# A change to a kernel

A Trainium2 kernel in raw Bass. Each change is traced through the code before it is run; then its result is given, and at the end why.

## The inputs

From the reference program:

~~~python
kernel_name = 'mk_dlrm_tower_d1_rec_r8_d8b130'
~~~

The reference program's inputs, by name, type and shape:

~~~text
dense_ctx: float32 [1024, 16]
ids: int32 [1024, 24]
tbl_0: float32 [125000, 16]
tbl_1: float32 [1250, 16]
tbl_2: float32 [1000, 16]
tbl_3: float32 [1000, 16]
tbl_4: float32 [1000, 16]
tbl_5: float32 [125000, 16]
tbl_6: float32 [12500, 16]
tbl_7: float32 [1250, 16]
tbl_8: float32 [1250, 16]
tbl_9: float32 [1000, 16]
tbl_10: float32 [125000, 16]
tbl_11: float32 [12500, 16]
tbl_12: float32 [125000, 16]
tbl_13: float32 [1000, 16]
tbl_14: float32 [12500, 16]
tbl_15: float32 [1000, 16]
tbl_16: float32 [1250, 16]
tbl_17: float32 [1000, 16]
tbl_18: float32 [125000, 16]
tbl_19: float32 [1250, 16]
tbl_20: float32 [1000, 16]
tbl_21: float32 [1000, 16]
tbl_22: float32 [1250, 16]
tbl_23: float32 [1250, 16]
W_top1: float32 [208, 512]
b_top1: float32 [512]
W_top2: float32 [512, 256]
b_top2: float32 [256]
W_top3: float32 [256, 1]
L0_rec_W0: float32 [576, 64]
L0_rec_W1: float32 [1536, 64]
L0_rec_W2: float32 [1536, 64]
~~~

## The kernel

This version passes the check below.

~~~python
from contextlib import ExitStack
import concourse.bass as bass
from concourse import mybir
F32 = mybir.dt.float32
ALU = mybir.AluOpType
ACT = mybir.ActivationFunctionType
AX = mybir.AxisListType
BATCH, F, D, H, DENSE = 1024, 24, 16, 64, 16
M1, M2 = 512, 256
TILE_ROWS = 128
TILES = BATCH // TILE_ROWS
UNITS = 2 * TILES
COLS = TILE_ROWS * D // 2
HALF = COLS // 2
RB = 8
KB = HALF // 128
FR, HR = 8, 16
NI, NJ = F // FR, H // HR
NP2 = NI * NJ
J3 = F // 2 + 1
ROWS_Q = KB * RB
NHALF = 2
LOADED = [slice(0, 64), slice(64, 128), slice(0, 128)]
ZR = 5
BEFORE = 2
SLOT = [("x2", n) for n in range(BEFORE)] + [("x1", i) for i in range(NI)] + \
       [("x2", n) for n in range(BEFORE, NP2)]
LAST_SLOT = [s for s in SLOT if s[0] == "x2"]
X0_STORES = 16 * (NI + 1)
PER_SLOT = len(SLOT)
POS = {s: n for n, s in enumerate(SLOT)}
assert PER_SLOT % ZR == 0
def made(u, what):
    return NI + PER_SLOT * u + POS[what] + 1
def cin_tower(nc, dense_t, ids, tables, w0a, w0b, w1, w2, wt1, bt1, wt2, bt2, wt3, ident, mask, out):
    x0_dram = nc.dram_tensor("x0_scratch", [TILES, 2, F + FR, COLS], F32, kind="Internal").ap()
    ctx = ExitStack()
    with ctx:
        def sb(name, shape, dt=F32):
            return ctx.enter_context(nc.sbuf_tensor(name, shape, dt))
        def bank(name):
            return ctx.enter_context(nc.psum_tensor(name, [128, 512], F32))
        def sem(name):
            return ctx.enter_context(nc.semaphore(name))
        ids_sb = sb("ids_sb", [128, TILES * F], mybir.dt.int32)
        ids_tile = sb("ids_tile", [128, F], mybir.dt.int32)
        id_sb = sb("id_sb", [128, 128])
        mask_sb = sb("mask_sb", [128, RB])
        w0_sb = sb("w0_sb", [128, NI, H])
        w0m_sb = sb("w0m_sb", [128, NI, H])
        w0s_sb = sb("w0s_sb", [128, NI, H])
        w1_sb = sb("w1_sb", [128, NP2, H])
        w2_sb = sb("w2_sb", [128, F // 2, H])
        wt1a_sb = sb("wt1a_sb", [H + DENSE, M1])
        wt1b_sb = sb("wt1b_sb", [2 * H, M1])
        wt2_sb = sb("wt2_sb", [128, M1 // 128, M2])
        wt3_sb = sb("wt3_sb", [128, M2 // 128])
        bt1_sb = sb("bt1_sb", [128, M1 // 128])
        bt2_sb = sb("bt2_sb", [128, M2 // 128])
        x0_rows = sb("x0_rows", [128, F * D])
        x0_cols = sb("x0_cols", [128, NI, TILE_ROWS])
        x0_blocks = sb("x0_blocks", [F, COLS])
        A = [[sb(f"A{e}{i}", [128, COLS]) for i in range(NI)] for e in range(2)]
        B = [[sb(f"B{e}{j}", [128, COLS]) for j in range(NJ)] for e in range(2)]
        C = [sb(f"C{i}", [128, COLS]) for i in range(NI)]
        Z = [sb(f"Z{r}", [128, COLS]) for r in range(ZR)]
        x0_unit = [sb(f"x0_unit{e}", [F, COLS]) for e in range(2)]
        x1_sb = sb("x1_sb", [128, HALF])
        x2_sb = sb("x2_sb", [128, HALF])
        x2_rows = sb("x2_rows", [128, KB, 128])
        x0_diag = [sb(f"x0_diag{e}", [128, 2 * KB, 2, J3, RB]) for e in range(2)]
        G = sb("G", [128, J3, BATCH])
        z1_q = sb("z1_q", [128, BATCH // 2])
        z1_dense = sb("z1_dense", [H + DENSE, BATCH])
        z23 = sb("z23", [128, BATCH])
        h1 = [[A[e][i] for e in range(2) for i in range(NI)][m] for m in range(M1 // 128)]
        h2 = [B[0][m] for m in range(M2 // 128)]
        y_sb = B[1][0][0:1, :]
        ps_x2 = [bank(f"ps_x2{e}") for e in range(2)]
        ps_x1 = bank("ps_x1")
        ps_x2r = bank("ps_x2r")
        ps_x0r = bank("ps_x0r")
        ps_g = [bank(f"ps_g{q}") for q in range(2)]
        ps_x0 = bank("ps_x0")
        ids_in = sem("ids_in")
        gathered = sem("gathered")
        ident_in, mask_in, w0_in, w1_in, tower_in = (sem(n) for n in (
            "ident_in", "mask_in", "w0_in", "w1_in", "tower_in"))
        A_in = [[sem(f"A_in{e}{i}") for i in range(NI)] for e in range(2)]
        B_in = [[sem(f"B_in{e}{j}") for j in range(NJ)] for e in range(2)]
        C_in = [sem(f"C_in{i}") for i in range(NI)]
        x0_unit_in = [sem(f"x0_unit_in{e}") for e in range(2)]
        x0_stored, y_stored = sem("x0_stored"), sem("y_stored")
        ids_ready = sem("ids_ready")
        gathers_begun, x0_turns_begun = sem("gathers_begun"), sem("x0_turns_begun")
        x0_turned = sem("x0_turned")
        z_used = sem("z_used")
        x2_turned, x0r_turned = sem("x2_turned"), sem("x0r_turned")
        g_summed = sem("g_summed")
        z3_summed, h1_summed, h2_summed, y_summed = (sem(n) for n in (
            "z3_summed", "h1_summed", "h2_summed", "y_summed"))
        x0_copied, x1_copied, x2_copied, x2r_copied = (sem(n) for n in (
            "x0_copied", "x1_copied", "x2_copied", "x2r_copied"))
        blocks_ready, diag_ready, g_copied = sem("blocks_ready"), sem("diag_ready"), sem("g_copied")
        A_ready = sem("A_ready")
        z_ready2, h1_ready, h2_ready, y_ready = (sem(n) for n in (
            "z_ready2", "h1_ready", "h2_ready", "y_ready"))
        z_ready = sem("z_ready")
        z1_ready = sem("z1_ready")
        w0_ready = sem("w0_ready")
        diag_fixed = sem("diag_fixed")
        def after(engine, semaphore, count):
            if not isinstance(count, int) or count > 0:
                engine.wait_ge(semaphore, count)
        block = ctx.enter_context(nc.Block())
        @block.gpsimd
        def _(pool):
            pool.dma_start(ids_sb[:, :], ids).then_inc(ids_in, 16)
            pool.wait_ge(ids_in, 16)
            def gather(t):
                if not isinstance(t, int):
                    pool.wait_ge(x0_turned, t)
                pool.tensor_copy(ids_tile[:, :], ids_sb[:, bass.ds(t * F, F)]).then_inc(ids_ready, 1)
                pool.wait_ge(ids_ready, t + 1)
                pool.sem_inc(gathers_begun, 1)
                for f in range(F):
                    pool.indirect_dma_start(
                        out=x0_rows[:, f * D:(f + 1) * D], out_offset=None, in_=tables[f],
                        in_offset=bass.IndirectOffsetOnAxis(ap=ids_tile[:, f:f + 1], axis=0),
                    ).then_inc(gathered, 16)
            gather(0)
            with pool.Fori(1, TILES) as t:
                gather(t)
        @block.sync
        def _(sp):
            sp.dma_start(id_sb[:, :], ident).then_inc(ident_in, 16)
            sp.dma_start(w0_sb[:, :, :], w0a).then_inc(w0_in, 16)
            sp.dma_start(w0m_sb[:, :, :], w0b).then_inc(w0_in, 16)
            sp.dma_start(mask_sb[:, :], mask).then_inc(mask_in, 16)
            sp.dma_start(w1_sb[:, :, :], w1).then_inc(w1_in, 16)
            def load_a(t, e, i):
                src = x0_dram[bass.ds(t, 1), e, FR * i:FR * (i + 1), :]
                p = LOADED[i]
                sp.dma_start(A[e][i][p, :], src.to_broadcast([(p.stop - p.start) // FR, FR, COLS]))\
                    .then_inc(A_in[e][i], 16)
            def load_c(t, e, i):
                src = x0_dram[bass.ds(t, 1), e, FR * i:FR * i + HR, :].rearrange("t f c -> (t f) c")
                sp.dma_start(C[i][:, :], src.unsqueeze(1).to_broadcast([HR, FR, COLS])).then_inc(C_in[i], 16)
            def load_b(u, e):
                sp.wait_ge(x1_copied, u + 1)
                for j in range(NJ):
                    for q in range(2):
                        src = x1_sb[H * q + HR * j:H * q + HR * (j + 1), :].unsqueeze(1)
                        sp.dma_start(B[e][j][:, HALF * q:HALF * (q + 1)], src.to_broadcast([HR, FR, HALF]))\
                            .then_inc(B_in[e][j], 16)
            def load_x0_unit(t, e):
                src = x0_dram[bass.ds(t, 1), e, 0:F, :].rearrange("t f c -> (t f) c")
                sp.dma_start(x0_unit[e][:, :], src).then_inc(x0_unit_in[e], 16)
            sp.wait_ge(x0_stored, X0_STORES)
            for i in range(NI):
                load_a(0, 0, i)
                load_c(0, 0, i)
            for i in range(NI):
                load_a(0, 1, i)
            load_x0_unit(0, 0)
            load_x0_unit(0, 1)
            load_b(0, 0)
            for i in range(NI):
                sp.wait_ge(z_ready, i + 1)
                load_c(0, 1, i)
            for dst, src in ((w2_sb[:, :, :], w2), (wt1a_sb[:, :], wt1[0]), (wt1b_sb[:, :], wt1[1]),
                             (wt2_sb[:, :, :], wt2), (wt3_sb[:, :], wt3), (bt1_sb[:, :], bt1),
                             (bt2_sb[:, :], bt2), (z1_dense[H:H + DENSE, :], dense_t)):
                sp.dma_start(dst, src).then_inc(tower_in, 16)
            with sp.Fori(1, TILES) as t:
                for e in range(2):
                    u = 2 * t + e
                    if e == 0:
                        sp.wait_ge(x0_stored, X0_STORES * (t + 1))
                    for i in range(NI):
                        sp.wait_ge(z_ready, made(u - 2, ("x1", i)))
                        load_c(t, e, i)
                    load_b(u - 1, 1 - e)
                    sp.wait_ge(z_ready, made(u - 2, ("x2", NJ - 1)))
                    load_a(t, e, 0)
                    sp.wait_ge(blocks_ready, u - 1)
                    load_x0_unit(t, e)
                    sp.wait_ge(z_ready, made(u - 2, ("x2", 2 * NJ - 1)))
                    load_a(t, e, 1)
                    sp.wait_ge(z_ready, made(u - 2, ("x2", 3 * NJ - 1)))
                    load_a(t, e, 2)
            load_b(UNITS - 1, 1)
            sp.wait_ge(y_ready, 2)
            sp.dma_start(out, y_sb).then_inc(y_stored, 16)
            sp.wait_ge(y_stored, 16)
        @block.vector
        def _(dve):
            dve.wait_ge(mask_in, 16)
            for e in range(2):
                for k in range(2 * KB):
                    nc.vector.tensor_copy(x0_diag[e][:, k, 0, J3 - 1, :], mask_sb[:, :])
                last = nc.vector.memset(x0_diag[e][:, :, 1, J3 - 1, :], 0.0)
            last.then_inc(diag_fixed, 1)
            dve.wait_ge(w0_in, 32)
            nc.vector.tensor_tensor(w0s_sb[:, :, :], w0_sb[:, :, :], w0m_sb[:, :, :], ALU.add)\
                .then_inc(w0_ready, 1)
            def by_d(x):
                return x[:, :].rearrange("p (d q b) -> p q d b", d=D, q=2)
            def by_q(x):
                return x[:, :].rearrange("p (q d b) -> p q d b", d=D, q=2)
            def product(s):
                after(dve, z_used, s - ZR + 1)
            def cross1(u, t, e, i, s, r):
                if i < NHALF:
                    dve.wait_ge(A_ready, NHALF * u + i + 1)
                else:
                    dve.wait_ge(A_in[e][i], 16 * (t + 1))
                dve.wait_ge(C_in[i], 16 * (u + 1))
                product(s)
                nc.vector.tensor_tensor(by_q(Z[r]), by_d(A[e][i]), by_d(C[i]), ALU.mult)\
                    .then_inc(z_ready, 1)
            def cross2(t, e, n, s, r):
                i, j = n // NJ, n % NJ
                if i == 0:
                    dve.wait_ge(B_in[e][j], 32 * (t + 1))
                product(s)
                nc.vector.tensor_tensor(by_q(Z[r]), by_d(A[e][i]), by_q(B[e][j]), ALU.mult)\
                    .then_inc(z_ready, 1)
            def sum_x1(u):
                dve.wait_ge(x1_copied, u + 1)
                nc.vector.tensor_reduce(
                    z1_q[:, bass.ds(u * ROWS_Q, ROWS_Q)],
                    x1_sb[:, :].rearrange("p (d b) -> p b d", d=D), AX.X, ALU.add)\
                    .then_inc(z1_ready, 1)
            def slot(t, e, order):
                u = 2 * t + e
                for pos, (kind, n) in enumerate(order):
                    s = NI + PER_SLOT * u + pos
                    r = (NI + pos) % ZR
                    if kind == "x1":
                        cross1(u + 1, t + e, 1 - e, n, s, r)
                    else:
                        cross2(t, e, n, s, r)
                    if pos == 10 and order is SLOT:
                        sum_x1(u + 1)
            for i in range(NI):
                cross1(0, 0, 0, i, i, i)
            sum_x1(0)
            slot(0, 0, SLOT)
            slot(0, 1, SLOT)
            with dve.Fori(1, TILES - 1) as t:
                slot(t, 0, SLOT)
                slot(t, 1, SLOT)
            slot(TILES - 1, 0, SLOT)
            slot(TILES - 1, 1, LAST_SLOT)
        def mm(out, lhsT, rhs, start=True, stop=True):
            return nc.tensor.matmul(out, lhsT, rhs, start=start, stop=stop)
        @block.tensor
        def _(pe):
            def turn_x0(t):
                pe.wait_ge(gathered, 16 * F * (t + 1))
                after(pe, x0_copied, t)
                for i in range(NI):
                    last = nc.tensor.transpose(ps_x0[:, 128 * i:128 * (i + 1)],
                                               x0_rows[:, 128 * i:128 * (i + 1)], id_sb[:, :])
                last.then_inc(x0_turned, 1)
            def cross1(u, i, s, r):
                if i == 0:
                    after(pe, x1_copied, u)
                pe.wait_ge(z_ready, s + 1)
                for q in range(2):
                    m = mm(ps_x1[H * q:H * (q + 1), :], w0s_sb[:, i, :], Z[r][:, HALF * q:HALF * (q + 1)],
                           i == 0, i == NI - 1)
                m.then_inc(z_used, 1)
            def cross2(u, e, n, s, r):
                if n == 0:
                    after(pe, x2_copied, u - 1)
                pe.wait_ge(z_ready, s + 1)
                for q in range(2):
                    m = mm(ps_x2[e][H * q:H * (q + 1), :], w1_sb[:, n, :], Z[r][:, HALF * q:HALF * (q + 1)],
                           n == 0, n == NP2 - 1)
                m.then_inc(z_used, 1)
            def turn_x2(u):
                pe.wait_ge(x2_copied, u + 1)
                after(pe, x2r_copied, u)
                for k in range(KB):
                    last = nc.tensor.transpose(ps_x2r[:, 128 * k:128 * (k + 1)],
                                               x2_sb[:, 128 * k:128 * (k + 1)], id_sb[:, :])
                last.then_inc(x2_turned, 1)
            def turn_x0_blocks(u):
                pe.wait_ge(blocks_ready, u + 1)
                after(pe, diag_ready, u)
                pe.sem_inc(x0_turns_begun, 1)
                for k in range(2 * KB):
                    last = nc.tensor.transpose(ps_x0r[:, F * k:F * (k + 1)],
                                               x0_blocks[:, 128 * k:128 * (k + 1)], id_sb[0:F, 0:F])
                last.then_inc(x0r_turned, 1)
            def sum_g(u, e, q):
                if q == 0:
                    pe.wait_ge(x2r_copied, u + 1)
                    pe.wait_ge(diag_ready, u + 1)
                if not (isinstance(u, int) and u < 1):
                    pe.wait_ge(g_copied, 2 * u - 1 + q)
                for k in range(KB):
                    for par in range(2):
                        last = mm(ps_g[q][H * par:H * (par + 1), J3 * RB * k:J3 * RB * (k + 1)],
                                  x2_rows[:, k, H * q:H * (q + 1)],
                                  x0_diag[e][:, KB * q + k, par, :, :].rearrange("p j b -> p (j b)"))
                last.then_inc(g_summed, 1)
            def slot(t, e, order, back=True, front=False):
                u = 2 * t + e
                for pos, (kind, n) in enumerate(order):
                    s = NI + PER_SLOT * u + pos
                    r = (NI + pos) % ZR
                    if kind == "x1":
                        cross1(u + 1, n, s, r)
                        continue
                    cross2(u, e, n, s, r)
                    if front and n == (9 if e else 0):
                        turn_x0(t + 1 + e)
                    if back and n == 1:
                        turn_x2(u - 1)
                    if back and n in (3, 4):
                        sum_g(u - 1, 1 - e, n - 3)
                    if n == 5:
                        turn_x0_blocks(u)
            pe.wait_ge(ident_in, 16)
            turn_x0(0)
            pe.wait_ge(w0_ready, 1)
            for i in range(NI):
                cross1(0, i, i, i)
            pe.wait_ge(w1_in, 16)
            slot(0, 0, SLOT, back=False, front=True)
            pe.wait_ge(diag_fixed, 1)
            slot(0, 1, SLOT, front=True)
            with pe.Fori(1, TILES - 2) as t:
                slot(t, 0, SLOT)
                slot(t, 1, SLOT, front=True)
            slot(TILES - 2, 0, SLOT)
            slot(TILES - 2, 1, SLOT)
            slot(TILES - 1, 0, SLOT)
            slot(TILES - 1, 1, LAST_SLOT)
            turn_x2(UNITS - 1)
            for q in range(2):
                sum_g(UNITS - 1, 1, q)
            pe.wait_ge(tower_in, 16 * 8)
            pe.wait_ge(g_copied, 2 * UNITS)
            for j in range(F // 2):
                for half in range(2):
                    last = mm(ps_x1[H * (1 - half):H * (2 - half), :], w2_sb[:, j, :],
                              G[:, j, 512 * half:512 * (half + 1)], j == 0, j == F // 2 - 1)
            last.then_inc(z3_summed, 1)
            pe.wait_ge(z_ready2, 5)
            n = 0
            for half in range(2):
                cols = slice(512 * half, 512 * (half + 1))
                for m in range(M1 // 128):
                    if n >= 2:
                        pe.wait_ge(h1_ready, n - 1)
                    ps = ps_x2[n % 2]
                    mm(ps[:, :], wt1a_sb[:, 128 * m:128 * (m + 1)], z1_dense[:, cols], True, False)
                    mm(ps[:, :], wt1b_sb[:, 128 * m:128 * (m + 1)], z23[:, cols], False, True)\
                        .then_inc(h1_summed, 1)
                    n += 1
            n = 0
            for half in range(2):
                cols = slice(512 * half, 512 * (half + 1))
                pe.wait_ge(h1_ready, (half + 1) * (M1 // 128))
                for m in range(M2 // 128):
                    if n >= 2:
                        pe.wait_ge(h2_ready, n - 1)
                    for k in range(M1 // 128):
                        last = mm(ps_g[n % 2][:, :], wt2_sb[:, k, 128 * m:128 * (m + 1)], h1[k][:, cols],
                                  k == 0, k == M1 // 128 - 1)
                    last.then_inc(h2_summed, 1)
                    n += 1
            for half in range(2):
                cols = slice(512 * half, 512 * (half + 1))
                pe.wait_ge(h2_ready, 2 * (half + 1))
                ps = (ps_x2r, ps_x0r)[half]
                for k in range(M2 // 128):
                    last = mm(ps[0:1, :], wt3_sb[:, k:k + 1], h2[k][:, cols], k == 0, k == M2 // 128 - 1)
                last.then_inc(y_summed, 1)
        @block.scalar
        def _(act):
            def copy_x0(t):
                act.wait_ge(x0_turned, t + 1)
                after(act, x0_stored, X0_STORES * t)
                nc.scalar.copy(x0_cols[:, :, :].rearrange("p i b -> p (i b)"), ps_x0[:, 0:NI * TILE_ROWS])\
                    .then_inc(x0_copied, 1)
            def store_x0(t):
                act.wait_ge(x0_copied, t + 1)
                for i in range(NI + 1):
                    v = x0_dram[bass.ds(t, 1), :, FR * i:FR * (i + 1), :]\
                        .rearrange("t e f (d b) -> (t f d) e b", d=D)
                    src = x0_cols[:, i % NI, :].rearrange("p (e b) -> p e b", e=2)
                    act.dma_start(v, src).then_inc(x0_stored, 16)
            def complete_a(t, e):
                for i in range(NHALF):
                    act.wait_ge(A_in[e][i], 16 * (t + 1))
                    nc.scalar.copy(A[e][i][LOADED[1 - i], :], A[e][i][LOADED[i], :]).then_inc(A_ready, 1)
            def order_x0(u, t, e):
                act.wait_ge(x0_unit_in[e], 16 * (t + 1))
                after(act, x0r_turned, u)
                nc.scalar.copy(x0_blocks[:, :].rearrange("f (k d b) -> f k d b", d=D, b=RB),
                               x0_unit[e][:, :].rearrange("f (d k b) -> f k d b", d=D, b=RB))\
                    .then_inc(blocks_ready, 1)
            def copy_x1(u, t, e):
                act.wait_ge(z_used, NI if isinstance(u, int) and u == 0 else made(u - 1, ("x1", NI - 1)))
                if not (isinstance(u, int) and u < 1):
                    for j in range(NJ):
                        act.wait_ge(B_in[1 - e][j], 32 * (t + e))
                after(act, z1_ready, u)
                nc.scalar.copy(x1_sb[:, :], ps_x1[:, :]).then_inc(x1_copied, 1)
            def copy_x2(u, e, products):
                act.wait_ge(z_used, products)
                after(act, x2_turned, u)
                nc.scalar.copy(x2_sb[:, :].rearrange("p (k d b) -> p k d b", d=D, b=RB),
                               ps_x2[e][:, :].rearrange("p (d k b) -> p k d b", d=D, b=RB)).then_inc(x2_copied, 1)
            def copy_x2_rows(u):
                act.wait_ge(x2_turned, u + 1)
                after(act, g_summed, 2 * u)
                nc.scalar.copy(x2_rows[:, :, :].rearrange("p k n -> p (k n)"), ps_x2r[:, :])\
                    .then_inc(x2r_copied, 1)
            def spread_x0(u, e):
                act.wait_ge(x0r_turned, u + 1)
                after(act, g_summed, 2 * (u - 1))
                for b in range(RB):
                    last = nc.scalar.activation(
                        x0_diag[e][:, :, :, 0:F // 2, b].rearrange("p k a j -> p k j a"),
                        ps_x0r[:, 0:2 * KB * F].rearrange("p (k j a) -> p k j a", k=2 * KB, a=2),
                        ACT.Copy, scale=mask_sb[:, b:b + 1])
                last.then_inc(diag_ready, 1)
            def copy_g(u, q):
                act.wait_ge(g_summed, 2 * u + q + 1)
                nc.scalar.copy(
                    G[:, :, bass.ds(q * (BATCH // 2) + u * ROWS_Q, ROWS_Q)].rearrange("p j (k b) -> p k j b", b=RB),
                    ps_g[q][:, 0:KB * J3 * RB].rearrange("p (k j b) -> p k j b", k=KB, j=J3))\
                    .then_inc(g_copied, 1)
            def slot(t, e, back=True, front=False, ahead=2):
                u = 2 * t + e
                if back:
                    copy_x2(u - 1, 1 - e, made(u - 1, ("x2", NP2 - 1)))
                if e == 0 and front:
                    copy_x0(1)
                    store_x0(1)
                if back:
                    copy_x2_rows(u - 1)
                order_x0(u, t, e)
                if ahead > 0:
                    copy_x1(u + 1, t + e, 1 - e)
                if back:
                    copy_g(u - 1, 0)
                    copy_g(u - 1, 1)
                spread_x0(u, e)
                if e == 1 and front:
                    copy_x0(t + 2)
                if ahead > 1:
                    complete_a(t + 1, e)
                if e == 1 and front:
                    store_x0(t + 2)
            copy_x0(0)
            store_x0(0)
            complete_a(0, 0)
            copy_x1(0, 0, 0)
            complete_a(0, 1)
            act.wait_ge(mask_in, 16)
            slot(0, 0, back=False, front=True)
            slot(0, 1, front=True)
            with act.Fori(1, TILES - 2) as t:
                slot(t, 0)
                slot(t, 1, front=True)
            slot(TILES - 2, 0)
            slot(TILES - 2, 1)
            slot(TILES - 1, 0, ahead=1)
            slot(TILES - 1, 1, ahead=0)
            copy_x2(UNITS - 1, 1, NI + PER_SLOT * UNITS - NI)
            copy_x2_rows(UNITS - 1)
            copy_g(UNITS - 1, 0)
            copy_g(UNITS - 1, 1)
            act.wait_ge(z1_ready, UNITS)
            act.wait_ge(tower_in, 16 * 8)
            act.wait_ge(g_copied, 2 * UNITS)
            for q in range(2):
                nc.scalar.copy(z1_dense[0:H, 512 * q:512 * (q + 1)], z1_q[H * q:H * (q + 1), :])\
                    .then_inc(z_ready2, 1)
            nc.scalar.copy(z23[0:H, :], G[0:H, J3 - 1, :]).then_inc(z_ready2, 1)
            act.wait_ge(z3_summed, 1)
            for half in range(2):
                nc.scalar.copy(z23[H:2 * H, 512 * half:512 * (half + 1)],
                               ps_x1[H * (1 - half):H * (2 - half), :]).then_inc(z_ready2, 1)
            n = 0
            for half in range(2):
                for m in range(M1 // 128):
                    act.wait_ge(h1_summed, n + 1)
                    nc.scalar.activation(h1[m][:, 512 * half:512 * (half + 1)], ps_x2[n % 2][:, :], ACT.Relu,
                                         bias=bt1_sb[:, m:m + 1]).then_inc(h1_ready, 1)
                    n += 1
            n = 0
            for half in range(2):
                for m in range(M2 // 128):
                    act.wait_ge(h2_summed, n + 1)
                    nc.scalar.activation(h2[m][:, 512 * half:512 * (half + 1)], ps_g[n % 2][:, :], ACT.Relu,
                                         bias=bt2_sb[:, m:m + 1]).then_inc(h2_ready, 1)
                    n += 1
            for half in range(2):
                act.wait_ge(y_summed, half + 1)
                nc.scalar.copy(y_sb[:, 512 * half:512 * (half + 1)], (ps_x2r, ps_x0r)[half][0:1, :])\
                    .then_inc(y_ready, 1)
def kernel(**inputs):
    import numpy as np
    import concourse.bacc as bacc
    from concourse import mybir as mb
    from concourse.bass_utils import run_bass_kernel_spmd
    a = {k: np.asarray(v) for k, v in inputs.items()}
    w0 = a["L0_rec_W0"].reshape(F, F, H)
    w0a = np.zeros((HR, FR, NI, H), w0.dtype)
    w0b = np.zeros((HR, FR, NI, H), w0.dtype)
    for i in range(NI):
        for g in range(HR):
            w0a[g, :, i] = w0[FR * i:FR * (i + 1), (FR * i + g) % F]
            if g >= FR:
                w0b[g, :, i] = w0[(FR * i + g) % F, FR * i:FR * (i + 1)]
    w1 = a["L0_rec_W1"].reshape(NI, FR, NJ, HR, H).transpose(3, 1, 0, 2, 4)
    w2 = a["L0_rec_W2"].reshape(F // 2, 128, H).transpose(1, 0, 2)
    wt1 = a["W_top1"]
    arrays = {
        "dense_t": a["dense_ctx"].reshape(TILES, 2, 2, ROWS_Q, DENSE).transpose(4, 2, 0, 1, 3).reshape(DENSE, BATCH),
        "ids": a["ids"].reshape(TILES, 128, F).transpose(1, 0, 2).reshape(128, TILES * F),
        "w0a": w0a.reshape(128, NI, H),
        "w0b": w0b.reshape(128, NI, H),
        "w1": w1.reshape(128, NP2, H),
        "w2": w2,
        "wt1_z1_dense": np.concatenate([wt1[0:H], wt1[3 * H:]], axis=0),
        "wt1_z2_z3": wt1[H:3 * H],
        "bt1": a["b_top1"].reshape(M1 // 128, 128).transpose(1, 0),
        "wt2": a["W_top2"].reshape(M1 // 128, 128, M2).transpose(1, 0, 2),
        "bt2": a["b_top2"].reshape(M2 // 128, 128).transpose(1, 0),
        "wt3": a["W_top3"].reshape(M2 // 128, 128).transpose(1, 0),
        "ident": np.eye(128, dtype=np.float32),
        "mask": np.tile(np.eye(RB, dtype=np.float32), (128 // RB, 1)),
    }
    for f in range(F):
        arrays[f"tbl_{f}"] = a[f"tbl_{f}"]
    nc = bacc.Bacc("TRN2", target_bir_lowering=False, num_devices=1)
    arrays = {k: np.ascontiguousarray(v) for k, v in arrays.items()}
    ap = {k: nc.dram_tensor(k, v.shape, mb.dt.from_np(v.dtype), kind="ExternalInput").ap()
          for k, v in arrays.items()}
    out = nc.dram_tensor("y", (1, BATCH), F32, kind="ExternalOutput").ap()
    cin_tower(nc, ap["dense_t"], ap["ids"], [ap[f"tbl_{f}"] for f in range(F)], ap["w0a"], ap["w0b"],
              ap["w1"], ap["w2"], (ap["wt1_z1_dense"], ap["wt1_z2_z3"]), ap["bt1"], ap["wt2"], ap["bt2"],
              ap["wt3"], ap["ident"], ap["mask"], out)
    y = run_bass_kernel_spmd(nc, [arrays], core_ids=[0]).results[0]["y"]
    return y.reshape(2, TILES, 2, ROWS_Q).transpose(1, 2, 0, 3).reshape(BATCH, 1)
~~~

## The check

Each version is built for the chip and then run in the instruction-level simulator with its race detector on. The run must end, and the outputs must be finite and agree with the reference within bounds. A version can fail by a data race, a semaphore race, a deadlock, NaN or inf, wrong values, a read of memory that it has not written, or a refusal by the build. The simulator fills memory that was never written with NaN and refuses most reads of bytes that still belong to an earlier tile.

## Change 1, to the kernel above

~~~diff
--- before.py
+++ after.py
@@ -10,6 +10,8 @@
 TILE_ROWS = 128
 TILES = BATCH // TILE_ROWS
 UNITS = 2 * TILES
+W = 4
+GROUPS = UNITS // W
 COLS = TILE_ROWS * D // 2
 HALF = COLS // 2
 RB = 8
@@ -19,6 +21,8 @@
 NP2 = NI * NJ
 J3 = F // 2 + 1
 ROWS_Q = KB * RB
+GQ = W * ROWS_Q
+GROWS = 2 * GQ
 NHALF = 2
 LOADED = [slice(0, 64), slice(64, 128), slice(0, 128)]
 ZR = 5
@@ -69,19 +73,21 @@
         x2_sb = sb("x2_sb", [128, HALF])
         x2_rows = sb("x2_rows", [128, KB, 128])
         x0_diag = [sb(f"x0_diag{e}", [128, 2 * KB, 2, J3, RB]) for e in range(2)]
-        G = sb("G", [128, J3, BATCH])
+        G = sb("G", [128, J3, GROWS])
         z1_q = sb("z1_q", [128, BATCH // 2])
-        z1_dense = sb("z1_dense", [H + DENSE, BATCH])
-        z23 = sb("z23", [128, BATCH])
-        h1 = [[A[e][i] for e in range(2) for i in range(NI)][m] for m in range(M1 // 128)]
-        h2 = [B[0][m] for m in range(M2 // 128)]
-        y_sb = B[1][0][0:1, :]
+        dense_sb = sb("dense_sb", [DENSE, BATCH])
+        z1_dense = sb("z1_dense", [H + DENSE, GROWS])
+        z23 = sb("z23", [128, GROWS])
+        h1 = [sb(f"h1_{m}", [128, GROWS]) for m in range(M1 // 128)]
+        h2 = [sb(f"h2_{m}", [128, GROWS]) for m in range(M2 // 128)]
+        y_sb = sb("y_sb", [1, BATCH])
         ps_x2 = [bank(f"ps_x2{e}") for e in range(2)]
         ps_x1 = bank("ps_x1")
         ps_x2r = bank("ps_x2r")
-        ps_x0r = bank("ps_x0r")
         ps_g = [bank(f"ps_g{q}") for q in range(2)]
         ps_x0 = bank("ps_x0")
+        ps_x0r = ps_x0
+        ps_tower = bank("ps_tower")
         ids_in = sem("ids_in")
         gathered = sem("gathered")
         ident_in, mask_in, w0_in, w1_in, tower_in = (sem(n) for n in (
@@ -103,8 +109,8 @@
             "x0_copied", "x1_copied", "x2_copied", "x2r_copied"))
         blocks_ready, diag_ready, g_copied = sem("blocks_ready"), sem("diag_ready"), sem("g_copied")
         A_ready = sem("A_ready")
-        z_ready2, h1_ready, h2_ready, y_ready = (sem(n) for n in (
-            "z_ready2", "h1_ready", "h2_ready", "y_ready"))
+        z12_ready, z3_ready, h1_ready, h2_ready, y_ready = (sem(n) for n in (
+            "z12_ready", "z3_ready", "h1_ready", "h2_ready", "y_ready"))
         z_ready = sem("z_ready")
         z1_ready = sem("z1_ready")
         w0_ready = sem("w0_ready")
@@ -164,13 +170,13 @@
                 load_a(0, 1, i)
             load_x0_unit(0, 0)
             load_x0_unit(0, 1)
-            load_b(0, 0)
             for i in range(NI):
                 sp.wait_ge(z_ready, i + 1)
                 load_c(0, 1, i)
+            load_b(0, 0)
             for dst, src in ((w2_sb[:, :, :], w2), (wt1a_sb[:, :], wt1[0]), (wt1b_sb[:, :], wt1[1]),
                              (wt2_sb[:, :, :], wt2), (wt3_sb[:, :], wt3), (bt1_sb[:, :], bt1),
-                             (bt2_sb[:, :], bt2), (z1_dense[H:H + DENSE, :], dense_t)):
+                             (bt2_sb[:, :], bt2), (dense_sb[:, :], dense_t)):
                 sp.dma_start(dst, src).then_inc(tower_in, 16)
             with sp.Fori(1, TILES) as t:
                 for e in range(2):
@@ -190,8 +196,8 @@
                     sp.wait_ge(z_ready, made(u - 2, ("x2", 3 * NJ - 1)))
                     load_a(t, e, 2)
             load_b(UNITS - 1, 1)
-            sp.wait_ge(y_ready, 2)
-            sp.dma_start(out, y_sb).then_inc(y_stored, 16)
+            sp.wait_ge(y_ready, GROUPS)
+            sp.dma_start(out, y_sb[:, :]).then_inc(y_stored, 16)
             sp.wait_ge(y_stored, 16)
         @block.vector
         def _(dve):
@@ -257,9 +263,10 @@
             return nc.tensor.matmul(out, lhsT, rhs, start=start, stop=stop)
         @block.tensor
         def _(pe):
-            def turn_x0(t):
+            def turn_x0(t, spread):
                 pe.wait_ge(gathered, 16 * F * (t + 1))
                 after(pe, x0_copied, t)
+                after(pe, diag_ready, spread)
                 for i in range(NI):
                     last = nc.tensor.transpose(ps_x0[:, 128 * i:128 * (i + 1)],
                                                x0_rows[:, 128 * i:128 * (i + 1)], id_sb[:, :])
@@ -287,8 +294,9 @@
                     last = nc.tensor.transpose(ps_x2r[:, 128 * k:128 * (k + 1)],
                                                x2_sb[:, 128 * k:128 * (k + 1)], id_sb[:, :])
                 last.then_inc(x2_turned, 1)
-            def turn_x0_blocks(u):
+            def turn_x0_blocks(u, tiles_turned):
                 pe.wait_ge(blocks_ready, u + 1)
+                pe.wait_ge(x0_copied, tiles_turned)
                 after(pe, diag_ready, u)
                 pe.sem_inc(x0_turns_begun, 1)
                 for k in range(2 * KB):
@@ -307,8 +315,53 @@
                                   x2_rows[:, k, H * q:H * (q + 1)],
                                   x0_diag[e][:, KB * q + k, par, :, :].rearrange("p j b -> p (j b)"))
                 last.then_inc(g_summed, 1)
-            def slot(t, e, order, back=True, front=False):
-                u = 2 * t + e
+            def sum_z3(g):
+                pe.wait_ge(g_copied, 2 * W * (g + 1))
+                after(pe, y_ready, g)
+                for j in range(F // 2):
+                    for q in range(2):
+                        last = mm(ps_tower[H * (1 - q):H * (2 - q), 0:GQ], w2_sb[:, j, :],
+                                  G[:, j, GQ * q:GQ * (q + 1)], j == 0, j == F // 2 - 1)
+                last.then_inc(z3_summed, 1)
+            def sum_h1(g, m, banks=(ps_tower,)):
+                if m == 0:
+                    pe.wait_ge(z12_ready, 4 * (g + 1))
+                    pe.wait_ge(z3_ready, 2 * (g + 1))
+                if m >= len(banks):
+                    pe.wait_ge(h1_ready, M1 // 128 * g + m + 1 - len(banks))
+                ps = banks[m % len(banks)][:, 0:GROWS]
+                mm(ps, wt1a_sb[:, 128 * m:128 * (m + 1)], z1_dense[:, :], True, False)
+                mm(ps, wt1b_sb[:, 128 * m:128 * (m + 1)], z23[:, :], False, True).then_inc(h1_summed, 1)
+            def sum_h2(g, m, banks=(ps_tower,)):
+                pe.wait_ge(h1_ready, M1 // 128 * (g + 1))
+                if m >= len(banks):
+                    pe.wait_ge(h2_ready, M2 // 128 * g + m + 1 - len(banks))
+                for k in range(M1 // 128):
+                    last = mm(banks[m % len(banks)][:, 0:GROWS], wt2_sb[:, k, 128 * m:128 * (m + 1)],
+                              h1[k][:, :], k == 0, k == M1 // 128 - 1)
+                last.then_inc(h2_summed, 1)
+            def sum_y(g):
+                pe.wait_ge(h2_ready, M2 // 128 * (g + 1))
+                for k in range(M2 // 128):
+                    last = mm(ps_tower[0:1, 0:GROWS], wt3_sb[:, k:k + 1], h2[k][:, :], k == 0, k == M2 // 128 - 1)
+                last.then_inc(y_summed, 1)
+            def tower(g, w, n):
+                if (w, n) == (0, 7):
+                    sum_z3(g)
+                if w == 1 and n in (2, 5, 8):
+                    sum_h1(g, n // 3)
+                if (w, n) == (2, 2):
+                    sum_h1(g, 3)
+                if (w, n) == (2, 8):
+                    sum_h2(g, 0)
+                if (w, n) == (3, 2):
+                    sum_h2(g, 1)
+                if (w, n) == (3, 7):
+                    sum_y(g)
+            def slot(g, w, order, back=True, front=False, towers=True):
+                t, e = 2 * g + w // 2, w % 2
+                u = W * g + w
+                turned = min(t + 2, TILES) if isinstance(t, int) else t + 2
                 for pos, (kind, n) in enumerate(order):
                     s = NI + PER_SLOT * u + pos
                     r = (NI + pos) % ZR
@@ -316,71 +369,43 @@
                         cross1(u + 1, n, s, r)
                         continue
                     cross2(u, e, n, s, r)
-                    if front and n == (9 if e else 0):
-                        turn_x0(t + 1 + e)
                     if back and n == 1:
                         turn_x2(u - 1)
                     if back and n in (3, 4):
                         sum_g(u - 1, 1 - e, n - 3)
                     if n == 5:
-                        turn_x0_blocks(u)
+                        turn_x0_blocks(u, turned)
+                    if towers:
+                        tower(g - 1, w, n)
+                    if front and e and n == 9:
+                        turn_x0(t + 2, u + 1)
+                    if front and e == 0 and n == 3:
+                        turn_x0(1, 0)
             pe.wait_ge(ident_in, 16)
-            turn_x0(0)
+            turn_x0(0, 0)
             pe.wait_ge(w0_ready, 1)
             for i in range(NI):
                 cross1(0, i, i, i)
             pe.wait_ge(w1_in, 16)
-            slot(0, 0, SLOT, back=False, front=True)
-            pe.wait_ge(diag_fixed, 1)
-            slot(0, 1, SLOT, front=True)
-            with pe.Fori(1, TILES - 2) as t:
-                slot(t, 0, SLOT)
-                slot(t, 1, SLOT, front=True)
-            slot(TILES - 2, 0, SLOT)
-            slot(TILES - 2, 1, SLOT)
-            slot(TILES - 1, 0, SLOT)
-            slot(TILES - 1, 1, LAST_SLOT)
+            for w in range(W):
+                slot(0, w, SLOT, back=w > 0, front=w in (0, 1, 3), towers=False)
+                if w == 0:
+                    pe.wait_ge(diag_fixed, 1)
+            pe.wait_ge(tower_in, 16 * 8)
+            with pe.Fori(1, GROUPS - 1) as g:
+                for w in range(W):
+                    slot(g, w, SLOT, front=w in (1, 3))
+            for w in range(W):
+                slot(GROUPS - 1, w, LAST_SLOT if w == W - 1 else SLOT)
             turn_x2(UNITS - 1)
             for q in range(2):
                 sum_g(UNITS - 1, 1, q)
-            pe.wait_ge(tower_in, 16 * 8)
-            pe.wait_ge(g_copied, 2 * UNITS)
-            for j in range(F // 2):
-                for half in range(2):
-                    last = mm(ps_x1[H * (1 - half):H * (2 - half), :], w2_sb[:, j, :],
-                              G[:, j, 512 * half:512 * (half + 1)], j == 0, j == F // 2 - 1)
-            last.then_inc(z3_summed, 1)
-            pe.wait_ge(z_ready2, 5)
-            n = 0
-            for half in range(2):
-                cols = slice(512 * half, 512 * (half + 1))
-                for m in range(M1 // 128):
-                    if n >= 2:
-                        pe.wait_ge(h1_ready, n - 1)
-                    ps = ps_x2[n % 2]
-                    mm(ps[:, :], wt1a_sb[:, 128 * m:128 * (m + 1)], z1_dense[:, cols], True, False)
-                    mm(ps[:, :], wt1b_sb[:, 128 * m:128 * (m + 1)], z23[:, cols], False, True)\
-                        .then_inc(h1_summed, 1)
-                    n += 1
-            n = 0
-            for half in range(2):
-                cols = slice(512 * half, 512 * (half + 1))
-                pe.wait_ge(h1_ready, (half + 1) * (M1 // 128))
-                for m in range(M2 // 128):
-                    if n >= 2:
-                        pe.wait_ge(h2_ready, n - 1)
-                    for k in range(M1 // 128):
-                        last = mm(ps_g[n % 2][:, :], wt2_sb[:, k, 128 * m:128 * (m + 1)], h1[k][:, cols],
-                                  k == 0, k == M1 // 128 - 1)
-                    last.then_inc(h2_summed, 1)
-                    n += 1
-            for half in range(2):
-                cols = slice(512 * half, 512 * (half + 1))
-                pe.wait_ge(h2_ready, 2 * (half + 1))
-                ps = (ps_x2r, ps_x0r)[half]
-                for k in range(M2 // 128):
-                    last = mm(ps[0:1, :], wt3_sb[:, k:k + 1], h2[k][:, cols], k == 0, k == M2 // 128 - 1)
-                last.then_inc(y_summed, 1)
+            sum_z3(GROUPS - 1)
+            for m in range(M1 // 128):
+                sum_h1(GROUPS - 1, m, (ps_tower, ps_x0))
+            for m in range(M2 // 128):
+                sum_h2(GROUPS - 1, m, (ps_tower, ps_x0))
+            sum_y(GROUPS - 1)
         @block.scalar
         def _(act):
             def copy_x0(t):
@@ -431,28 +456,81 @@
                         ps_x0r[:, 0:2 * KB * F].rearrange("p (k j a) -> p k j a", k=2 * KB, a=2),
                         ACT.Copy, scale=mask_sb[:, b:b + 1])
                 last.then_inc(diag_ready, 1)
-            def copy_g(u, q):
+            def copy_g(u, g, w, q):
                 act.wait_ge(g_summed, 2 * u + q + 1)
+                if w == 0 and q == 0:
+                    after(act, z3_summed, g)
+                    after(act, z12_ready, 4 * g)
+                at = GQ * q + ROWS_Q * w
                 nc.scalar.copy(
-                    G[:, :, bass.ds(q * (BATCH // 2) + u * ROWS_Q, ROWS_Q)].rearrange("p j (k b) -> p k j b", b=RB),
+                    G[:, :, at:at + ROWS_Q].rearrange("p j (k b) -> p k j b", b=RB),
                     ps_g[q][:, 0:KB * J3 * RB].rearrange("p (k j b) -> p k j b", k=KB, j=J3))\
                     .then_inc(g_copied, 1)
-            def slot(t, e, back=True, front=False, ahead=2):
-                u = 2 * t + e
+            def copy_z12(g):
+                act.wait_ge(z1_ready, W * (g + 1))
+                act.wait_ge(g_copied, 2 * W * (g + 1))
+                after(act, h1_summed, M1 // 128 * g)
+                for q in range(2):
+                    nc.scalar.copy(z1_dense[0:H, GQ * q:GQ * (q + 1)],
+                                   z1_q[H * q:H * (q + 1), bass.ds(GQ * g, GQ)]).then_inc(z12_ready, 1)
+                nc.scalar.copy(z1_dense[H:H + DENSE, :], dense_sb[:, bass.ds(GROWS * g, GROWS)])\
+                    .then_inc(z12_ready, 1)
+                nc.scalar.copy(z23[0:H, :], G[0:H, J3 - 1, :]).then_inc(z12_ready, 1)
+            def copy_z3(g):
+                act.wait_ge(z3_summed, g + 1)
+                for q in range(2):
+                    nc.scalar.copy(z23[H:2 * H, GQ * q:GQ * (q + 1)], ps_tower[H * (1 - q):H * (2 - q), 0:GQ])\
+                        .then_inc(z3_ready, 1)
+            def relu_h1(g, m, banks=(ps_tower,)):
+                act.wait_ge(h1_summed, M1 // 128 * g + m + 1)
+                if m == 0:
+                    after(act, h2_summed, M2 // 128 * g)
+                nc.scalar.activation(h1[m][:, :], banks[m % len(banks)][:, 0:GROWS], ACT.Relu, bias=bt1_sb[:, m:m + 1])\
+                    .then_inc(h1_ready, 1)
+            def relu_h2(g, m, banks=(ps_tower,)):
+                act.wait_ge(h2_summed, M2 // 128 * g + m + 1)
+                if m == 0:
+                    after(act, y_summed, g)
+                nc.scalar.activation(h2[m][:, :], banks[m % len(banks)][:, 0:GROWS], ACT.Relu, bias=bt2_sb[:, m:m + 1])\
+                    .then_inc(h2_ready, 1)
+            def copy_y(g):
+                act.wait_ge(y_summed, g + 1)
+                nc.scalar.copy(y_sb[:, bass.ds(GROWS * g, GROWS)], ps_tower[0:1, 0:GROWS]).then_inc(y_ready, 1)
+            def slot(g, w, back=True, front=False, towers=True, ahead=2):
+                t, e = 2 * g + w // 2, w % 2
+                u = W * g + w
                 if back:
                     copy_x2(u - 1, 1 - e, made(u - 1, ("x2", NP2 - 1)))
+                    copy_x2_rows(u - 1)
+                order_x0(u, t, e)
+                if towers and w == 1:
+                    relu_h1(g - 1, 0)
+                if towers and w == 2:
+                    relu_h1(g - 1, 3)
+                if towers and w == 3:
+                    relu_h2(g - 1, 1)
+                if ahead > 0:
+                    copy_x1(u + 1, t + e, 1 - e)
                 if e == 0 and front:
                     copy_x0(1)
                     store_x0(1)
                 if back:
-                    copy_x2_rows(u - 1)
-                order_x0(u, t, e)
-                if ahead > 0:
-                    copy_x1(u + 1, t + e, 1 - e)
-                if back:
-                    copy_g(u - 1, 0)
-                    copy_g(u - 1, 1)
+                    before = (g - 1, W - 1) if w == 0 else (g, w - 1)
+                    copy_g(u - 1, *before, 0)
+                    copy_g(u - 1, *before, 1)
+                if towers and w == 0:
+                    copy_z12(g - 1)
+                if towers and w == 1:
+                    relu_h1(g - 1, 1)
                 spread_x0(u, e)
+                if towers and w == 0:
+                    copy_z3(g - 1)
+                if towers and w == 1:
+                    relu_h1(g - 1, 2)
+                if towers and w == 2:
+                    relu_h2(g - 1, 0)
+                if towers and w == 3:
+                    copy_y(g - 1)
                 if e == 1 and front:
                     copy_x0(t + 2)
                 if ahead > 1:
@@ -465,48 +543,25 @@
             copy_x1(0, 0, 0)
             complete_a(0, 1)
             act.wait_ge(mask_in, 16)
-            slot(0, 0, back=False, front=True)
-            slot(0, 1, front=True)
-            with act.Fori(1, TILES - 2) as t:
-                slot(t, 0)
-                slot(t, 1, front=True)
-            slot(TILES - 2, 0)
-            slot(TILES - 2, 1)
-            slot(TILES - 1, 0, ahead=1)
-            slot(TILES - 1, 1, ahead=0)
-            copy_x2(UNITS - 1, 1, NI + PER_SLOT * UNITS - NI)
+            for w in range(W):
+                slot(0, w, back=w > 0, front=w in (0, 1, 3), towers=False)
+            act.wait_ge(tower_in, 16 * 8)
+            with act.Fori(1, GROUPS - 1) as g:
+                for w in range(W):
+                    slot(g, w, front=w in (1, 3))
+            for w in range(W):
+                slot(GROUPS - 1, w, ahead=min(2, W - 1 - w))
+            copy_x2(UNITS - 1, 1, PER_SLOT * UNITS)
             copy_x2_rows(UNITS - 1)
-            copy_g(UNITS - 1, 0)
-            copy_g(UNITS - 1, 1)
-            act.wait_ge(z1_ready, UNITS)
-            act.wait_ge(tower_in, 16 * 8)
-            act.wait_ge(g_copied, 2 * UNITS)
             for q in range(2):
-                nc.scalar.copy(z1_dense[0:H, 512 * q:512 * (q + 1)], z1_q[H * q:H * (q + 1), :])\
-                    .then_inc(z_ready2, 1)
-            nc.scalar.copy(z23[0:H, :], G[0:H, J3 - 1, :]).then_inc(z_ready2, 1)
-            act.wait_ge(z3_summed, 1)
-            for half in range(2):
-                nc.scalar.copy(z23[H:2 * H, 512 * half:512 * (half + 1)],
-                               ps_x1[H * (1 - half):H * (2 - half), :]).then_inc(z_ready2, 1)
-            n = 0
-            for half in range(2):
-                for m in range(M1 // 128):
-                    act.wait_ge(h1_summed, n + 1)
-                    nc.scalar.activation(h1[m][:, 512 * half:512 * (half + 1)], ps_x2[n % 2][:, :], ACT.Relu,
-                                         bias=bt1_sb[:, m:m + 1]).then_inc(h1_ready, 1)
-                    n += 1
-            n = 0
-            for half in range(2):
-                for m in range(M2 // 128):
-                    act.wait_ge(h2_summed, n + 1)
-                    nc.scalar.activation(h2[m][:, 512 * half:512 * (half + 1)], ps_g[n % 2][:, :], ACT.Relu,
-                                         bias=bt2_sb[:, m:m + 1]).then_inc(h2_ready, 1)
-                    n += 1
-            for half in range(2):
-                act.wait_ge(y_summed, half + 1)
-                nc.scalar.copy(y_sb[:, 512 * half:512 * (half + 1)], (ps_x2r, ps_x0r)[half][0:1, :])\
-                    .then_inc(y_ready, 1)
+                copy_g(UNITS - 1, GROUPS - 1, W - 1, q)
+            copy_z12(GROUPS - 1)
+            copy_z3(GROUPS - 1)
+            for m in range(M1 // 128):
+                relu_h1(GROUPS - 1, m, (ps_tower, ps_x0))
+            for m in range(M2 // 128):
+                relu_h2(GROUPS - 1, m, (ps_tower, ps_x0))
+            copy_y(GROUPS - 1)
 def kernel(**inputs):
     import numpy as np
     import concourse.bacc as bacc
@@ -525,7 +580,7 @@
     w2 = a["L0_rec_W2"].reshape(F // 2, 128, H).transpose(1, 0, 2)
     wt1 = a["W_top1"]
     arrays = {
-        "dense_t": a["dense_ctx"].reshape(TILES, 2, 2, ROWS_Q, DENSE).transpose(4, 2, 0, 1, 3).reshape(DENSE, BATCH),
+        "dense_t": a["dense_ctx"].reshape(GROUPS, W, 2, ROWS_Q, DENSE).transpose(4, 0, 2, 1, 3).reshape(DENSE, BATCH),
         "ids": a["ids"].reshape(TILES, 128, F).transpose(1, 0, 2).reshape(128, TILES * F),
         "w0a": w0a.reshape(128, NI, H),
         "w0b": w0b.reshape(128, NI, H),
@@ -551,4 +606,4 @@
               ap["w1"], ap["w2"], (ap["wt1_z1_dense"], ap["wt1_z2_z3"]), ap["bt1"], ap["wt2"], ap["bt2"],
               ap["wt3"], ap["ident"], ap["mask"], out)
     y = run_bass_kernel_spmd(nc, [arrays], core_ids=[0]).results[0]["y"]
-    return y.reshape(2, TILES, 2, ROWS_Q).transpose(1, 2, 0, 3).reshape(BATCH, 1)
+    return y.reshape(GROUPS, 2, W, ROWS_Q).transpose(0, 2, 1, 3).reshape(BATCH, 1)
~~~

### Trace

1. Hunks in order.
- Constants: W=4, GROUPS=4, GQ=128, GROWS=256.
- SBUF: G, z1_dense, z23 shrink to 256 columns; new dense_sb, h1, h2, y_sb. PSUM: `ps_x0r = ps_x0`, new ps_tower.
- z_ready2 splits into z12_ready, z3_ready.
- SP: load_b(0,0) moves after load_c(0,1,i); dense goes to dense_sb; y_ready waits for 4.
- PE: turn_x0 waits on diag_ready, turn_x0_blocks on x0_copied; per-group tower; slot(g,w); turn_x0(1) moves from n=0 to n=3.
- ACT: copy_g per group, copy_z12, copy_z3, relus, copy_y; copy_x0(1) moves after copy_x1.
- Host: dense and y layouts.

2. Space. Banks: 2+1+1+2+1+1 = 8. G falls from 52 KiB to 13 KiB per partition; additions are about 14 KiB. It fits.

3. SP prologue. load_c(0,1,i) waits z_ready 1..3, given by DVE cross1(0), which needs A, C(0,0) and z_used not at all (s<5). load_b(0,0) needs x1_copied 1, independent of C(0,1). No cycle.

4. Does slot u=0 deadlock? SLOT: x2 0, x2 1, x1 0..2, x2 2..11. PE order: n=0, 1, cross1(1), n=2, n=3, turn_x0(1,0), n=4, n=5, turn_x0_blocks(0, turned=2).
- turn_x0(1) needs gathered 768; Pool gather(1) needs x0_turned 1, already given.
- turn_x0_blocks needs blocks_ready 1, x0_copied 2.
- ACT order: order_x0(0), copy_x1(1), copy_x0(1), store_x0(1), spread_x0(0). copy_x1(1) waits z_used made(0,x1 2) = 8, given before n=2; B_in[0] 32; z1_ready 1 from sum_x1(0). copy_x0(1) waits x0_turned 2.
All are met in order.

5. Shared bank ps_x0/ps_x0r, alternation.
- turn_x0(1): after x0_copied 1; no block transpose yet.
- turn_x0_blocks(u) waits x0_copied ≥ t+2 and diag_ready ≥ u. Tile t+1 is the last one turned before slots 2t and 2t+1 reach n=5, since turn_x0(t+2) comes at n=9 of slot 2t+1. Count t+2 covers it.
- turn_x0(t+2, u+1) waits diag_ready u+1, the spread of the same slot. ACT does spread_x0(u), then copy_x0(t+2).
- Last: fronts at u=1,3,...,11 turn tiles 2..7; at t=6 turned=8, at t=7 min gives 8. x0_copied ends at 8.
In the loop t ≤ 5, so t+2 ≤ 7. Both ACT readers are reads on one engine. The bank is ordered.

6. Does PE's new wait at n=9 (diag_ready u+1, odd u) hang? ACT before spread_x0(u): copy_x2(u-1), x2_rows (PE n=1), order_x0, relu, copy_x1(u+1), copy_g (n=3,4), relu_h1(g-1,1) (PE n=5 at w=1), spread (x0r_turned, n=5). copy_x1(u+1) needs B_in of unit u and z1_ready u+1, which DVE gave in slot u-1 at pos 10. Each producer precedes n=9. order_x0(u) needs x0_unit_in from SP, which follows store_x0 made two slots earlier, as before.

7. Tower on ps_tower, group g-1 during group g.
- w=0: PE sum_z3 at n=7 waits g_copied 8g, y_ready g-1. ACT copy_g(u-1) gives 8g in the same slot; copy_y(g-2) was in the previous slot.
- copy_z12(g-1) waits z1_ready 4g (sum_x1(4g-1), slot 4g-2), h1_summed 4(g-1): protects z1_dense and z23 from earlier reads.
- copy_z3 waits z3_summed g, follows copy_z12 on ACT, so the h1_summed wait also covers z23[H:].
- w=1: sum_h1(0) at n=2 waits z12 4g, z3_ready 2g; sum_h1(m) waits h1_ready 4(g-1)+m. `n // 3` gives 0, 1, 2. ACT relu 0 precedes copy_x1(u+1) and copy_g; PE reaches n=2 with only x2_copied u from ACT. n=5 needs relu 0; n=8 needs relu 1, placed after copy_g. No cycle.
- w=2: sum_h1(3) needs relu 2 (previous slot); sum_h2(0) at n=8 waits h1_ready 4g; relu_h2(0) after spread.
- w=3: sum_h2(1) at n=2 waits h2_ready 2(g-1)+1; sum_y at n=7 waits 2g; copy_y after spread. ACT copy_y precedes copy_x0(t+2), PE n=7 precedes n=9.
h1 rewrites wait h2_summed 2g, h2 rewrites wait y_summed g. The bank alternates strictly.

8. G reuse. copy_g(w=0,q=0) for group g runs in slot (g,1) and waits z3_summed g and z12_ready 4g, covering PE's reads and ACT's own read of G. Later copies follow that wait on ACT and write disjoint columns. With w=0 in the loop `before = (g-1, 3)`, at = 96 or 224, static. Earlier writes of the same columns are ordered through g_copied 8g waited in copy_z12.

9. Same-engine overwrites. z1_dense and z23 rewrites follow h1_summed, which followed z12_ready and z3_ready. h1[m] rewrites follow h2_summed, after h1_ready. Chained.

10. Accumulation flags in sum_z3: q=0 writes partitions 64..127, q=1 0..63, different quadrants. The Trainium skill, PSUM — Partial Sum Buffer, states that groups in different quadrants of a bank are independent. Other tower groups start with start=True.

11. Tail with banks (ps_tower, ps_x0).
- sum_h1(3,1) writes ps_x0 without own wait. Last reader is spread_x0(15). sum_g(15) waited diag_ready 16 on PE earlier. Closed.
- sum_h1 m=2 waits h1_ready 13, m=3 waits 14: relu 0 and relu 1 done.
- sum_h2 waits h1_ready 16 for both m; different banks.
- sum_y waits h2_ready 8. sum_z3(3) waits y_ready 3, g_copied 32.
- copy_x2(15) waits z_used 240: 3 + 15·15 + 12 = 240.
In the last slot LAST_SLOT still has n=2, 7, and ACT runs relu_h2, copy_y. ahead = 2,2,1,0 matches the old values.

12. Counted semaphores. tower_in waits the full 128 on PE and ACT before group 1. SP issues those DMAs right after load_b(0,0). z12_ready, z3_ready, h1_ready come from ACT alone; all waits are on one producer. x0_stored: copy_x0(t) waits 64t before the next stores are issued; SP waits 64(t+1) at t. Could store t+1 increments meet that wait? ACT itself waits for exactly 64(t+1) before copy_x0(t+1), so the count is reached before the later stores exist. For t=1, store_x0(2) comes after copy_x0(2)'s wait on 128.

13. Operands. z1_dense[64:80] from dense_sb[0:16]: ACT copy starting at partitions 0 and 64, both quadrant starts, 16 partitions. dense_sb is written by DMA under tower_in. Dynamic slices `bass.ds(GQ*g, GQ)` with g-1 ≤ 1 in the loop stay in range. y_sb is fully written by four copy_y before y_ready 4.

14. Layout. Row = 64u + 32q + r, u = 4g+w. Group column = 128q + 32w + r. dense reshape (g,w,q,r,d) → (d,g,q,w,r) matches. z1_q column 32u = 128g + 32w, partition half q, matches. z3 for half q sits at partitions H(1-q) on both PE and ACT. Output (g,q,w,r) → (g,w,q,r) matches.

15. Weighing. No cycle, unordered access or index fault turned up. The riskiest new access is the shared ps_x0/ps_x0r bank, closed by `pe.wait_ge(x0_copied, tiles_turned)` and `after(pe, diag_ready, spread)`, and in the tail by the diag_ready 16 wait in sum_g. Larger loop bodies raise register use, on which the Trainium skill does not say a limit. The version is expected to pass.

Verdict before the run: it passes the check (chance of passing: 80 in 100).

### Result

The version passed the check.

## Why change 1 passed

A near version failed with a data race:

~~~text
PsumBankConflict: PSUM bank conflict (core 0): Activation READ(ps_x0r) and the earlier PE WRITE(ps_x0r) both use PSUM bank 4, partitions 0-31, and nothing orders them: the earlier instruction is PE instruction #286 and engine Activation is only synchronized with PE instructions through #276.
Prior Instruction I-1236 :  PE Matmult out=[dt.float32@ps_x0r_set+256:[[512, 64], [1, 128]]] in=[dt.float32@G_set+640:[[3328, 128], [1, 128]], dt.float32@w2_sb_set+128:[[768, 128], [1, 64]]] start_tensor_calc=False stop_tensor_calc=False tile_size=(128, 64) tile_position=(0, 0) 
[cut]
~~~

From that version to this one (the hunks that bear on the fault; 5 others are left out):

~~~diff
--- before.py
+++ after.py
@@ -85,8 +85,8 @@
         ps_x1 = bank("ps_x1")
         ps_x2r = bank("ps_x2r")
-        ps_x0r = bank("ps_x0r")
         ps_g = [bank(f"ps_g{q}") for q in range(2)]
         ps_x0 = bank("ps_x0")
-        ps_tower = [ps_x0r[:, 512 - GROWS:512], ps_x0[:, 0:GROWS]]
+        ps_x0r = ps_x0
+        ps_tower = bank("ps_tower")
         ids_in = sem("ids_in")
         gathered = sem("gathered")
@@ -264,8 +264,8 @@
         @block.tensor
         def _(pe):
-            def turn_x0(t, tower_copied=lambda: None):
+            def turn_x0(t, spread):
                 pe.wait_ge(gathered, 16 * F * (t + 1))
                 after(pe, x0_copied, t)
-                tower_copied()
+                after(pe, diag_ready, spread)
                 for i in range(NI):
                     last = nc.tensor.transpose(ps_x0[:, 128 * i:128 * (i + 1)],
@@ -295,6 +295,7 @@
                                                x2_sb[:, 128 * k:128 * (k + 1)], id_sb[:, :])
                 last.then_inc(x2_turned, 1)
-            def turn_x0_blocks(u):
+            def turn_x0_blocks(u, tiles_turned):
                 pe.wait_ge(blocks_ready, u + 1)
+                pe.wait_ge(x0_copied, tiles_turned)
                 after(pe, diag_ready, u)
                 pe.sem_inc(x0_turns_begun, 1)
@@ -320,43 +321,40 @@
                 for j in range(F // 2):
                     for q in range(2):
-                        last = mm(ps_tower[0][H * (1 - q):H * (2 - q), 0:GQ], w2_sb[:, j, :],
+                        last = mm(ps_tower[H * (1 - q):H * (2 - q), 0:GQ], w2_sb[:, j, :],
                                   G[:, j, GQ * q:GQ * (q + 1)], j == 0, j == F // 2 - 1)
                 last.then_inc(z3_summed, 1)
-            def sum_h1(g, m, tiles_turned):
-                n = M1 // 128 * g + m
+            def sum_h1(g, m, banks=(ps_tower,)):
                 if m == 0:
                     pe.wait_ge(z12_ready, 4 * (g + 1))
                     pe.wait_ge(z3_ready, 2 * (g + 1))
-                if m >= 2:
-                    pe.wait_ge(h1_ready, n - 1)
-                if m % 2:
-                    pe.wait_ge(x0_copied, tiles_turned)
-                ps = ps_tower[m % 2]
+                if m >= len(banks):
+                    pe.wait_ge(h1_ready, M1 // 128 * g + m + 1 - len(banks))
+                ps = banks[m % len(banks)][:, 0:GROWS]
                 mm(ps, wt1a_sb[:, 128 * m:128 * (m + 1)], z1_dense[:, :], True, False)
                 mm(ps, wt1b_sb[:, 128 * m:128 * (m + 1)], z23[:, :], False, True).then_inc(h1_summed, 1)
-            def sum_h2(g, m, tiles_turned):
+            def sum_h2(g, m, banks=(ps_tower,)):
                 pe.wait_ge(h1_ready, M1 // 128 * (g + 1))
-                if m % 2:
-                    pe.wait_ge(x0_copied, tiles_turned)
+                if m >= len(banks):
+                    pe.wait_ge(h2_ready, M2 // 128 * g + m + 1 - len(banks))
                 for k in range(M1 // 128):
-                    last = mm(ps_tower[m][:, :], wt2_sb[:, k, 128 * m:128 * (m + 1)], h1[k][:, :],
-                              k == 0, k == M1 // 128 - 1)
+                    last = mm(banks[m % len(banks)][:, 0:GROWS], wt2_sb[:, k, 128 * m:128 * (m + 1)],
+                              h1[k][:, :], k == 0, k == M1 // 128 - 1)
                 last.then_inc(h2_summed, 1)
             def sum_y(g):
                 pe.wait_ge(h2_ready, M2 // 128 * (g + 1))
                 for k in range(M2 // 128):
-                    last = mm(ps_tower[0][0:1, :], wt3_sb[:, k:k + 1], h2[k][:, :], k == 0, k == M2 // 128 - 1)
+                    last = mm(ps_tower[0:1, 0:GROWS], wt3_sb[:, k:k + 1], h2[k][:, :], k == 0, k == M2 // 128 - 1)
                 last.then_inc(y_summed, 1)
-            def tower(g, w, n, tiles_turned):
+            def tower(g, w, n):
                 if (w, n) == (0, 7):
                     sum_z3(g)
                 if w == 1 and n in (2, 5, 8):
-                    sum_h1(g, n // 3, tiles_turned)
+                    sum_h1(g, n // 3)
                 if (w, n) == (2, 2):
-                    sum_h1(g, 3, tiles_turned)
+                    sum_h1(g, 3)
                 if (w, n) == (2, 8):
-                    sum_h2(g, 0, tiles_turned)
+                    sum_h2(g, 0)
                 if (w, n) == (3, 2):
-                    sum_h2(g, 1, tiles_turned)
+                    sum_h2(g, 1)
                 if (w, n) == (3, 7):
                     sum_y(g)
~~~

PSUM has eight banks and all eight were taken, so the interleaved tower needed a home. That is where the near version broke. The near version used `ps_tower = [ps_x0r[:, 512 - GROWS:512], ps_x0[:, 0:GROWS]]`, so `sum_z3` wrote columns from 256 of the `ps_x0r` bank; the message shows that matmul (`ps_x0r_set+256`, inputs `G` and `w2_sb`). The unordered ScalarE read is likely `spread_x0`, which reads columns 0 to 191 and waits only on `x0r_turned` and `g_summed`, both raised before `sum_z3` at n=7. The columns are disjoint, the bank and partitions 0-31 are shared.

The rule comes from the Trainium skill, PSUM — Partial Sum Buffer: two engines on one bank and quadrant collide even at different addresses. The message agrees. In the original kernel only `turn_x0_blocks` wrote that bank during the slots, behind `diag_ready`.

This version gives the tower its own bank, `ps_tower = bank("ps_tower")`, and pays with `ps_x0r = ps_x0`. There, during the slots, every PE write waits for the last ScalarE read: `pe.wait_ge(x0_copied, tiles_turned)` and `after(pe, diag_ready, u)` in `turn_x0_blocks`, `after(pe, x0_copied, t)` and `after(pe, diag_ready, spread)` in `turn_x0`. On `ps_tower`, `y_ready`, `z3_ready`, `h1_ready` and `h2_ready` make writes and reads alternate. Removing these waits: not run. A chip run: not run.

The trace in hindsight. The forecast was right. Steps 5, 7 and 11 decided it, tracing each bank's alternation. Step 3 holds, with "not at all" said of z_used alone: `cross1` waits on `A_ready` or `A_in` and on `C_in[i]`; only the `z_used` wait drops out for s<5. Step 7's counts "h2_summed 2g" and "y_summed g" hold with g as the argument of `relu_h1` and `relu_h2`; during group g that argument is g-1. Step 6 miscounts in "two slots earlier": `store_x0` for a tile runs in slot 2t-3, four slots before `order_x0` of its odd unit 2t+1 (three for u=3); its conclusion stands. Step 4 leaves out one pair: `spread_x0(0)` reads the bank after `x0r_turned` 1, which follows `turn_x0(1, 0)` on PE. The result settles the register doubt of step 15: the build accepted the loops.

To carry over. When a change packs a new accumulator into a PSUM bank already in use, list every TensorE write and every ScalarE or VectorE access of the whole bank and quadrant, and find what orders each pair on two different engines, in both directions; between two engines disjoint columns protect nothing.
